# A change to a kernel

A Trainium2 kernel in Tile. Each change is traced through the code before it is run; then its result is given, and at the end why.

## The inputs

The reference program's inputs, by name, type and shape:

~~~text
x: float32 [4, 512, 512]
ctx_2048: float32 [4, 1024, 512]
mask_BxS2_bf1: bool [4, 1024]
L0_attn_wq_comp: float32 [512, 128]
L0_attn_wq_up: float32 [128, 2048]
L0_attn_wk: float32 [512, 128]
L0_attn_wv: float32 [512, 128]
L0_attn_q_norm_w: float32 [128]
L0_attn_k_norm_w: float32 [128]
L0_attn_sink_logit: float32 [16]
L0_attn_out_w1: float32 [4, 512, 512]
L0_attn_out_w2: float32 [2048, 512]
L0_xattn_Wq: float32 [512, 512]
L0_xattn_Wk: float32 [512, 128]
L0_xattn_Wv: float32 [512, 128]
L0_xattn_Wo: float32 [512, 512]
L0_ffn_w_gate: float32 [2048, 512]
L0_ffn_w_up: float32 [2048, 512]
L0_ffn_w_down: float32 [512, 2048]
~~~

## The kernel

This version passes the check below. Parts that the changes do not touch are left out, as marked.

~~~python
import math
from contextlib import ExitStack
import numpy as np
import concourse.bass as bass
import concourse.tile as tile
from concourse import mybir
from concourse.bass import ts
from concourse.masks import make_identity
from concourse._compat import with_exitstack
F32 = mybir.dt.float32
F32R = mybir.dt.float32r
BF16 = mybir.dt.bfloat16
U32 = mybir.dt.uint32
U8 = mybir.dt.uint8
AF = mybir.ActivationFunctionType
ALU = mybir.AluOpType
AX = mybir.AxisListType
PSUM = bass.MemoryType.PSUM
P = 128
B, T, D = 4, 512, 512
NT = B * T // P
QT = T // P
DC = D // P
G = 4
HG = 4
HEADS = G * HG
KEYS = 1024
KT = KEYS // P
DH = 32
FF = 2048
FC = FF // P
LN_EPS = 1e-5
RMS_EPS = 1e-6
Q_EPS = 1e-5
NEG = -1e30
FAR = -(2.0 ** 100)
MAGIC = 12582912.0
HAD_SCALE = float(np.float32(1.0 / np.sqrt(FF)))
R_POS, R_OFF, R_TOP = 3 * DH, 3 * DH + 2, 3 * DH + 3
# ... lines 40 to 47 left out
):
    nc = tc.nc
    const = ctx.enter_context(tc.tile_pool(name="const", bufs=1))
    resid = ctx.enter_context(tc.tile_pool(name="resid", bufs=1))
    small = ctx.enter_context(tc.tile_pool(name="small", bufs=4))
    xres = resid.tile([P, NT, D], F32, name="xres")
    for t in range(QT):
        nc.sync.dma_start(out=xres[:, t, :], in_=x[0, ts(t, P)])
    ident = const.tile([P, P], F32, name="ident")
    make_identity(nc, ident)
    ident_b = const.tile([P, P], BF16, name="ident_b")
    nc.vector.tensor_copy(ident_b, ident)
    neghalf = const.tile([P, QT], F32, name="neghalf")
    nc.gpsimd.memset(neghalf, -0.5)
    least = const.tile([P, 2, QT], F32, name="least")
    nc.gpsimd.memset(least[:, 0], LN_EPS)
    nc.gpsimd.memset(least[:, 1], Q_EPS)
    def power_neg_half(dst, src):
        nc.gpsimd.tensor_tensor(dst, src, neghalf[:, :src.shape[1]], ALU.pow)
    def row_stats(t0, n):
        stats = small.tile([P, QT, 6], F32, name="stats", bufs=2)
        mv = small.tile([P, QT, 2], F32, name="mv")
        for i in range(n):
            nc.vector.bn_stats(stats[:, i, :], xres[:, t0 + i, :])
            nc.vector.bn_aggr(mv[:, i, :], stats[:, i, :])
        return mv
    def layernorm_stats(t0, n):
        mv = row_stats(t0, n)
        veps = small.tile([P, QT], F32, name="veps")
        rstd = small.tile([P, QT], F32, name="rstd")
        nc.vector.tensor_scalar(veps[:, :n], mv[:, :n, 1], LN_EPS, None, ALU.add)
        power_neg_half(rstd[:, :n], veps[:, :n])
        return mv, rstd
    def norm_of(t0, n):
        mv = row_stats(t0, n)
        veps, rstd, shift = (
            small.tile([P, QT], F32, name=name, bufs=1) for name in ("veps2", "rstd2", "shift")
# ... lines 85 to 93 left out
    def norm_rows(dst, t, i, rstd, shift):
        nc.scalar.activation(
            dst, xres[:, t, :], AF.Identity, bias=shift[:, i:i + 1], scale=rstd[:, i:i + 1]
        )
    def normalize(dst, t, i, mv, rstd):
        nc.vector.tensor_scalar(
            dst, xres[:, t, :], mv[:, i, 0:1], rstd[:, i:i + 1], ALU.subtract, ALU.mult
        )
    def transpose_rows(pool, src, dst, tag="tr", copy=None):
        ps = pool.tile([P, DC, P], F32, tag=tag, name="tr_ps")
        for c in range(DC):
            nc.tensor.transpose(ps[:, c, :], src[:, ts(c, P)], ident)
        (copy or nc.scalar.copy)(dst, ps)
    dram = ctx.enter_context(tc.tile_pool(name="dram", bufs=1, space=bass.MemoryType.DRAM))
    ternary = {
        "g": dram.tile([P, DC, FF], BF16, name="tern_g"),
        "u": dram.tile([P, DC, FF], BF16, name="tern_u"),
        "d": dram.tile([P, FC, D], BF16, name="tern_d"),
    }
    steps = const.tile([P, 3], F32, name="steps")
    magic = const.tile([P, 3], F32, name="magic")
    for i, value in enumerate((MAGIC, MAGIC + 127.0, 127.0)):
        nc.gpsimd.memset(magic[:, i:i + 1], value)
    xw = ctx.enter_context(tc.tile_pool(name="xw", bufs=1))
    cxp = ctx.enter_context(tc.tile_pool(name="cxp", bufs=2))
    wk_sb = xw.tile([P, DC, P], F32, name="wk_sb")
    wv_sb = xw.tile([P, DC, P], F32, name="wv_sb")
    wq_sb = xw.tile([P, HG, DC, P], F32, name="wq_sb")
    wo_sb = xw.tile([P, HG, D], F32, name="wo_sb")
    ones32 = xw.tile([P, DH], F32, name="ones32")
    nc.gpsimd.memset(ones32, 1.0)
    some_all = xw.tile([P, B], F32, name="some_all")
    key_rows = dram.tile([B, 2, KEYS], F32R, name="key_rows")
    query_rows = dram.tile([HG, 3, G, T], F32R, name="query_rows")
# ... lines 128 to 142 left out
    bank, values_pool = {}, {}
    def some_bank(shape, name):
        return bank["pool"].tile(shape, F32, tag=bank["tag"], name=name)
    def move(out, in_, by=None):
        (by or nc.sync).dma_start(out=out.bitcast(F32), in_=in_.bitcast(F32))
    def transpose4(src, dst, copy):
        ps = some_bank([P, DC, P], "tr_ps")
        for c in range(DC):
            nc.tensor.transpose(ps[:, c, :], src[:, ts(c, P)], ident)
        copy(dst, ps)
    class KeysValues:
        def __init__(self, b):
            self.b, self.cxT, self.kH = b, {}, {}
            self.kL = bx.tile([P, KEYS], F32R, name="kL", bufs=2)
            self.cx = self.load(0)
        def load(self, quarter):
            cxs = []
            for i in range(2):
                cx = cxp.tile([P, D], F32, name="cx")
                at = (2 * quarter + i) * P
                nc.sync.dma_start(out=cx, in_=context[self.b, at:at + P])
                cxs.append(cx)
            return cxs
        def turn(self, quarter):
            self.cxT[quarter] = bx.tile([P, DC, 2 * P], F32, name="cxT", bufs=2)
            for i, cx in enumerate(self.cx):
                transpose4(
                    cx, self.cxT[quarter][:, :, ts(i, P)],
                    nc.vector.tensor_copy if i % 2 else nc.scalar.copy,
                )
            if quarter < 3:
                self.cx = self.load(quarter + 1)
        def keys(self, quarter):
# ... lines 176 to 182 left out
            if quarter % 2 == 0:
                self.kH[half] = bx.tile([P, T], F32R, tag="t", name="kH", bufs=3)
# ... lines 185 to 190 left out
        def send(self, half, by=None):
            ks, at = kss[self.b % 2], ts(half, T)
            for r, src in ((0, self.kH[half]), (2 * DH, self.kH[half]), (DH, self.kL[:, at])):
                for g in range(G):
                    move(ks[r:r + DH, g, at], src[g * DH:(g + 1) * DH, :], by)
        def rows(self):
            ks = kss[self.b % 2]
            for r, n, of in ((R_POS, 2, 0), (R_OFF, 1, 1)):
                for i in range(n):
                    move(
                        ks[r + i:r + i + 1, :, :],
                        key_rows[self.b:self.b + 1, of].unsqueeze(1).to_broadcast([1, G, KEYS]),
                        nc.gpsimd,
                    )
        def values(self, quarter):
            if quarter == 0:
                self.va = values_pool["bp"].tile([P, KT, P], F32, name="va", bufs=2)
            v_ps = some_bank([P, 2, P], "v_ps")
            for i in range(2):
                for c in range(DC):
                    nc.tensor.matmul(
                        v_ps[:, i, :], lhsT=self.cxT[quarter][:, c, ts(i, P)], rhs=wv_sb[:, c, :],
                        start=(c == 0), stop=(c == DC - 1),
                    )
            nc.scalar.copy(self.va[:, 2 * quarter:2 * quarter + 2, :], v_ps)
    def rows_of(b):
        hT = bx.tile([P, DC, T], F32, name="h2T")
# ... lines 218 to 220 left out
        for i in range(QT + 1):
            if i < QT:
                h = bx.tile([P, D], F32, name="h2", bufs=2)
# ... lines 224 to 228 left out
    def queries(m, half):
        b, hh = divmod(m, HG)
        if half == 0:
            qHs[m] = bx.tile([P, T], F32R, tag="t", name="qH", bufs=3)
            qLs[m] = bx.tile([P, T], F32R, name="qL", bufs=3)
        qH, qL, at = qHs[m], qLs[m], ts(half, 2 * P)
# ... lines 235 to 244 left out
    def send_queries(m, by=None):
        qs = qss[m % HG]
        for r, src in ((0, qHs[m]), (DH, qHs[m]), (2 * DH, qLs[m])):
            for g in range(G):
                move(qs[r:r + DH, g, :], src[g * DH:(g + 1) * DH, :], by)
    def scale_of(amax, factor):
        inv = small.tile([P, QT], F32, tag="qinv", name="qinv")[:, :amax.shape[1]]
        nc.vector.reciprocal(inv, amax)
        nc.vector.tensor_scalar(inv, inv, 128.0 * factor, None, ALU.mult)
        return inv
    def quantize(dst, src, inv):
        nc.scalar.activation(src, src, AF.Identity, bias=magic[:, 0:1], scale=inv)
        nc.scalar.activation(dst, src, AF.Relu, bias=magic[:, 1:2], scale=-1.0)
    def take_back(dst, src):
        nc.scalar.activation(dst, src, AF.Identity, bias=magic[:, 2:3], scale=-1.0)
    xqTs, sgus = {}, {}
    sgu_all = const.tile([P, 2, NT], F32, name="sgu_all")
    def ffn_rows(t0, n, pool, tags, bufs, places):
        rstd, shift = norm_of(t0, n)
        yield
        h = pool.tile([P, n, D], F32, tag=tags[0], name="h3", bufs=bufs[0])
# ... lines 266 to 268 left out
        peaks = small.tile([P, 2, QT], F32, name="peaks", bufs=1)
        nc.scalar.copy(peaks[:, 1], least[:, 1])
        for i in range(n):
            nc.vector.tensor_reduce(
                peaks[:, 0, i:i + 1], h[:, i, :], AX.X, ALU.max, apply_absolute_value=True
            )
        amax, inv = (small.tile([P, QT], F32, name=name, bufs=1) for name in ("amax1", "inv1"))
# ... lines 276 to 284 left out
        xq = pool.tile([P, n, D], BF16, tag=tags[1], name="xq", bufs=bufs[1])
# ... lines 286 to 290 left out
        for i0 in range(0, n, 2):
            yield
            ps = bank["pool"].tile([P, 2, DC, P], BF16, tag=bank["tag"], name="xq_ps")
            for i in range(2):
                for c in range(DC):
                    nc.tensor.transpose(ps[:, i, c, :], xq[:, i0 + i, ts(c, P)], ident_b)
            to = places(i0)
            take_back(to, ps)
            for i in range(2):
                xqTs[t0 + i0 + i] = to[:, i]
    def butterfly(src, dst, n):
        a, o = (
            z.rearrange("p (n two s) i -> p n two (s i)", two=2, s=1 << n) for z in (src, dst)
        )
        nc.vector.tensor_tensor(o[:, :, 0, :], a[:, :, 0, :], a[:, :, 1, :], ALU.add)
        nc.vector.tensor_tensor(o[:, :, 1, :], a[:, :, 0, :], a[:, :, 1, :], ALU.subtract)
    class Tile:
        def __init__(self, t):
            self.t, self.u_ps, self.sl = t, {}, {}
        def gated_mm(self, n):
            if n == 0:
                self.mid = bw.tile([P, FC, P], F32, tag="qs3", name="mid")
            g_ps = gup.tile([P, 512], F32, tag="gu", name="g_ps")
            u_ps = gup.tile([P, 512], F32, tag="gu", name="u_ps")
            for acc, w in ((g_ps, wT["g"]), (u_ps, wT["u"])):
                for c in range(DC):
                    nc.tensor.matmul(
                        acc, lhsT=xqTs[self.t][:, c, :], rhs=w[c][:, ts(n, 512)],
                        start=(c == 0), stop=(c == DC - 1),
                    )
            self.u_ps[n], self.sl[n] = u_ps, cxp.tile([P, 512], F32, tag="cx", name="sl")
            nc.scalar.activation(self.sl[n], g_ps, AF.Silu, scale=sgus[self.t][:, 0:1])
        def gated_mul(self, n):
            u_ps, sl = self.u_ps[n], self.sl[n]
            nc.vector.scalar_tensor_tensor(
                self.mid[:, 4 * n:4 * n + 4, :], u_ps.rearrange("p (f i) -> p f i", i=P),
                sgus[self.t][:, 1:2], sl.rearrange("p (f i) -> p f i", i=P), ALU.mult, ALU.mult
            )
        def first(self, half):
            if half == 0:
                self.mix = bw.tile([P, FC, P], F32, tag="qs2", name="mix")
            butterfly(self.mid[:, ts(half, 8), :], self.mix[:, ts(half, 8), :], 0)
        def turn(self, q):
            if q == 0:
                self.mT = {}
            self.mT[q] = c2.tile([P, 4, P], F32, name="mT")
            transpose_rows(
                ctr, self.mix[:, 4 * q:4 * q + 4, :].rearrange("p f i -> p (f i)"), self.mT[q]
            )
        def inner(self, q):
            if q == 0:
                self.y = [
                    c1.tile([P, FC, P], F32, name=f"y{i}", bufs=2) for i in range(2)
                ]
            y_ps = cmm.tile([P, 4, P], F32, tag="mm", name="y_ps")
            for k in range(4):
                nc.tensor.matmul(
                    y_ps[:, k, :], lhsT=self.mT[q][:, k, :], rhs=had, start=True, stop=True
                )
            nc.scalar.copy(self.y[0][:, 4 * q:4 * q + 4, :], y_ps)
        def outer(self, n):
            butterfly(self.y[(n + 1) % 2], self.y[n % 2], n)
        def peak(self):
            self.yf = self.y[1].rearrange("p f i -> p (f i)")
            amax = small.tile([P, 1], F32, tag="amax2", name="amax2")
            nc.vector.tensor_reduce(amax, self.yf, AX.X, ALU.max, apply_absolute_value=True)
            nc.vector.tensor_scalar(amax, amax, HAD_SCALE, Q_EPS, ALU.mult, ALU.max)
            inv = scale_of(amax, HAD_SCALE)
            self.sd = small.tile([P, 1], F32, tag="sd", name="sd")
            nc.vector.tensor_tensor(self.sd, steps[:, 2:3], amax, ALU.mult)
            self.inv2 = inv
        def by_vector(self, half):
            return self.t == NT - 1 and half == 1
        def quantize(self, half):
            if half == 0:
                self.yq = c2.tile([P, FF], BF16, name="yq")
                self.yqT = c2.tile([P, FC, P], BF16, name="yqT")
            at = ts(half, FF // 2)
            yq, yf = self.yq[:, at], self.yf[:, at]
            if self.by_vector(half):
                nc.vector.tensor_scalar(yf, yf, self.inv2, MAGIC, ALU.mult, ALU.add)
                nc.vector.tensor_scalar(yq, yf, MAGIC + 127.0, MAGIC, ALU.min, ALU.subtract)
            else:
                quantize(yq, yf, self.inv2)
        def back(self, q):
            ps = cmm.tile([P, 8, P], BF16, tag="mm", name="yq_ps")
            for k in range(8):
                nc.tensor.transpose(ps[:, k, :], self.yq[:, ts(8 * q + k, P)], ident_b)
            if self.by_vector(q):
                nc.vector.tensor_copy(self.yqT[:, 8 * q:8 * q + 8, :], ps)
            else:
                take_back(self.yqT[:, 8 * q:8 * q + 8, :], ps)
        def down(self):
            self.d_ps = cdp.tile([P, D], F32, name="d_ps") if self.t != NT - 2 else \
                gup.tile([P, D], F32, tag="gu", name="d_ps")
            for f in range(FC):
                nc.tensor.matmul(
                    self.d_ps, lhsT=self.yqT[:, f, :], rhs=wT["d"][f],
                    start=(f == 0), stop=(f == FC - 1),
                )
        def result(self):
            res = c2.tile([P, D], F32, name="res")
            nc.vector.scalar_tensor_tensor(
                res, self.d_ps, self.sd, xres[:, self.t, :], ALU.mult, ALU.add
            )
            b, i = divmod(self.t, QT)
            nc.sync.dma_start(out=out[b, i * P:(i + 1) * P, :], in_=res)
    with tc.tile_pool(name="aw", bufs=1) as aw, tc.tile_pool(name="akv", bufs=2) as akv, \
            tc.tile_pool(name="a2", bufs=2) as a2, \
            tc.tile_pool(name="aq", bufs=1, space=PSUM) as qp, \
            tc.tile_pool(name="asc", bufs=1, space=PSUM) as scp, \
            tc.tile_pool(name="af", bufs=2, space=PSUM) as fp:
        early, late = ExitStack(), ExitStack()
        ap = early.enter_context(tc.tile_pool(name="ap", bufs=2, side="right"))
        wqc_sb = aw.tile([P, DC, P], F32, name="wqc_sb")
        nc.sync.dma_start(out=wqc_sb, in_=wq_comp.rearrange("(c p) n -> p c n", p=P))
        wkv_sb = aw.tile([P, DC, 2 * P], F32, name="wkv_sb")
        nc.sync.dma_start(out=wkv_sb[:, :, 0:P], in_=wk.rearrange("(c p) n -> p c n", p=P))
        nc.sync.dma_start(out=wkv_sb[:, :, P:2 * P], in_=wv.rearrange("(c p) n -> p c n", p=P))
        cos_sb = aw.tile([P, QT, 64], F32, name="cos_sb")
        nc.sync.dma_start(out=cos_sb, in_=c_cos.rearrange("(t p) n -> p t n", p=P))
        sin_sb = aw.tile([P, QT, 64], F32, name="sin_sb")
        nc.sync.dma_start(out=sin_sb, in_=c_sin.rearrange("(t p) n -> p t n", p=P))
        kq_col = aw.tile([P, 2], F32, name="kq_col")
        nc.sync.dma_start(out=kq_col[:, 0:1], in_=k_norm_w.rearrange("(p o) -> p o", o=1))
        nc.sync.dma_start(out=kq_col[:, 1:2], in_=q_norm_w.rearrange("(p o) -> p o", o=1))
        kw_col = aw.tile([P, 1], F32, name="kw_col")
        nc.vector.scalar_tensor_tensor(
            kw_col, kq_col[:, 0:1], 1.0 / math.sqrt(P), kq_col[:, 1:2], ALU.mult, ALU.mult
        )
        wqu_sb = aw.tile([P, HEADS * P], F32, name="wqu_sb")
        nc.sync.dma_start(out=wqu_sb, in_=wq_up)
        sink_sb = aw.tile([P, HEADS], F32, name="sink_sb")
        nc.sync.dma_start(out=sink_sb, in_=sink.partition_broadcast(P))
        nsink_sb = aw.tile([P, HEADS], F32, name="nsink_sb")
        nc.vector.tensor_scalar(nsink_sb, sink_sb, -1.0, None, ALU.mult)
        older = aw.tile([P, P], F32, name="older")
        nc.gpsimd.memset(older, 0.0)
        nc.gpsimd.affine_select(
            out=older, in_=older, compare_op=ALU.is_ge, fill=1.0, base=0,
            pattern=[[-1, P]], channel_multiplier=1,
        )
        older_t = aw.tile([P, P], F32, name="older_t")
        nc.gpsimd.memset(older_t, 1.0)
        nc.gpsimd.affine_select(
            out=older_t, in_=older_t, compare_op=ALU.is_gt, fill=0.0, base=0,
            pattern=[[-1, P]], channel_multiplier=1,
        )
        newer_t = aw.tile([P, P], F32, name="newer_t")
        nc.gpsimd.memset(newer_t, 0.0)
        nc.gpsimd.affine_select(
            out=newer_t, in_=newer_t, compare_op=ALU.is_gt, fill=1.0, base=0,
            pattern=[[-1, P]], channel_multiplier=1,
        )
        neg_sb = aw.tile([P, P], F32, name="neg_sb")
        nc.gpsimd.memset(neg_sb, NEG)
        def heads(ap):
            return ap.unsqueeze(1).to_broadcast([P, HG, P])
        def of_tile(t, qt):
            return lambda lo, hi: t[:, qt, lo:hi].unsqueeze(1).to_broadcast([P, HG, hi - lo])
        def of_tiles(t, i0, n):
            return lambda lo, hi: t[:, i0:i0 + n, lo:hi]
        def rope(dst, src, n, cos, sin):
            sq = a2.tile([P, n, P], F32, tag="sq", name="sq", bufs=1)
            nc.scalar.activation(sq, src, AF.Square)
            nc.scalar.copy(dst[:, :, 64:P], src[:, :, 64:P])
            ra = a2.tile([P, n, 64], F32, tag="ra", name="ra", bufs=1)
            rb = a2.tile([P, n, 64], F32, tag="rb", name="rb", bufs=1)
            nc.vector.tensor_tensor(ra, src[:, :, 0:64], cos(0, 64), ALU.mult)
            nc.vector.tensor_tensor(rb[:, :, 0:32], src[:, :, 32:64], sin(0, 32), ALU.mult)
            nc.vector.tensor_tensor(rb[:, :, 32:64], src[:, :, 0:32], sin(32, 64), ALU.mult)
            nc.vector.tensor_tensor(dst[:, :, 0:64], ra, rb, ALU.add)
            ss = small.tile([P, HG], F32, tag="ss", name="ss")
            nc.vector.tensor_reduce(ss[:, :n], sq, AX.X, ALU.add)
            nc.vector.tensor_scalar(ss[:, :n], ss[:, :n], 1.0 / P, RMS_EPS, ALU.mult, ALU.add)
            rs = small.tile([P, HG], F32, tag="rs", name="rs")
            power_neg_half(rs[:, :n], ss[:, :n])
            return rs
        made = {}
        def before(b):
            hT = ap.tile([P, DC, T], F32, name="hT", bufs=1)
            at_once = 1 if b == 0 else QT
            for i in range(QT):
                if i % at_once == 0:
                    mv, rstd = layernorm_stats(b * QT + i, at_once)
                h = ap.tile([P, D], F32, name="h", bufs=1) if b else a2.tile([P, D], F32, tag="q", name="h")
                normalize(h, b * QT + i, i % at_once, mv, rstd)
                if b:
                    yield
                transpose_rows(fp, h, hT[:, :, ts(i, P)], tag="f")
                if b == 0:
                    yield
            qc_ps = fp.tile([P, T], F32, tag="f", name="qc_ps")
            for c in range(DC):
                nc.tensor.matmul(
                    qc_ps, lhsT=wqc_sb[:, c, :], rhs=hT[:, c, :], start=(c == 0), stop=(c == DC - 1)
                )
                if c == 1:
                    yield
            qcT = akv.tile([P, T], F32, name="qcT")
            nc.scalar.copy(qcT, qc_ps)
            yield
            v = akv.tile([P, QT, P], F32, name="v")
            kn = ap.tile([P, QT, P], F32, name="kn", bufs=1)
            for i0 in (0, 2):
                kv_ps = fp.tile([P, 2, 2 * P], F32, tag="f", name="kv_ps")
                for i in range(2):
                    for c in range(DC):
                        nc.tensor.matmul(
                            kv_ps[:, i, :], lhsT=hT[:, c, ts(i0 + i, P)], rhs=wkv_sb[:, c, :],
                            start=(c == 0), stop=(c == DC - 1),
                        )
                    if i == 0:
                        yield
                nc.scalar.copy(v[:, i0:i0 + 2, :], kv_ps[:, :, P:2 * P])
                rs = rope(
                    kn[:, i0:i0 + 2, :], kv_ps[:, :, 0:P], 2,
                    of_tiles(cos_sb, i0, 2), of_tiles(sin_sb, i0, 2),
                )
                nc.gpsimd.tensor_tensor(
                    kn[:, i0:i0 + 2, :], kn[:, i0:i0 + 2, :],
                    rs[:, :2].unsqueeze(2).to_broadcast([P, 2, P]), ALU.mult,
                )
                yield
            ktr = fp.tile([P, QT, P], F32, tag="f", name="ktr")
            for i in range(QT):
                nc.tensor.transpose(ktr[:, i, :], kn[:, i, :], ident)
            kT = akv.tile([P, T], F32, name="kT")
            nc.vector.tensor_scalar(
                kT, ktr.rearrange("p t k -> p (t k)"), kw_col, None, ALU.mult
            )
            made[b] = qcT, kT, v
            yield
        wf = aw.tile([P, HEADS, D], F32, name="wf")
        def fold():
            w2s = {}
            def turned(n):
                g, h = divmod(n, HG)
                if h == 0:
                    w2s[g] = ap.tile([P, DC, D], F32, name="w2")
                    nc.sync.dma_start(
                        out=w2s[g], in_=out_w2[g * D:(g + 1) * D].rearrange("(c p) o -> p c o", p=P)
                    )
                w1 = ap.tile([P, D], F32, name="w1")
                nc.sync.dma_start(out=w1, in_=out_w1[g, ts(h, P)])
                w1T = ap.tile([P, DC, P], F32, name="w1T")
                transpose_rows(fp, w1, w1T, tag="y", copy=nc.vector.tensor_copy)
                return w1T
            w1T = turned(0)
            yield
            for n in range(HEADS):
                after = turned(n + 1) if n + 1 < HEADS else None
                f_ps = fp.tile([P, D], F32, tag="y", name="f_ps")
                for c in range(DC):
                    nc.tensor.matmul(
                        f_ps, lhsT=w1T[:, c, :], rhs=w2s[n // HG][:, c, :],
                        start=(c == 0), stop=(c == DC - 1),
                    )
                    yield
                nc.scalar.copy(wf[:, n, :], f_ps)
                w1T = after
        def project(t, attnT):
            y = fp.tile([P, D], F32, tag="y", name="y")
            for h in range(HEADS):
                nc.tensor.matmul(
                    y, lhsT=attnT[:, h, :], rhs=wf[:, h, :], start=(h == 0), stop=(h == HEADS - 1)
                )
                yield
            nc.vector.tensor_tensor(xres[:, t, :], y, xres[:, t, :], ALU.add)
        def ternary_weights():
            ones = aw.tile([P, 1], F32, name="ones")
            nc.gpsimd.memset(ones, 1.0)
            invs = aw.tile([P, 3], F32, name="invs")
            def chunk(n, k):
                raw = ap.tile([P, 4, 512], F32, tag="w2", name="raw")
                w = (w_gate, w_up, w_down)[n]
                of = w[:, ts(k, 512)] if n == 2 else w[ts(k, 512)]
                nc.sync.dma_start(out=raw, in_=of.rearrange("(r p) n -> p r n", p=P))
                return raw
            for n in range(3):
                part = small.tile([P, 8], F32, tag="part", name="part", bufs=1)
                for k in range(4):
                    raw = chunk(n, k)
                    for h in range(2):
                        nc.vector.tensor_reduce(
                            part[:, 2 * k + h:2 * k + h + 1], raw[:, 2 * h:2 * h + 2, :], AX.XY, ALU.add,
                            apply_absolute_value=True,
                        )
                    yield
                tot_ps = fp.tile([P, 8], F32, tag="f", name="tot_ps")
                nc.tensor.matmul(
                    tot_ps, lhsT=ones.to_broadcast([P, P]), rhs=part, start=True, stop=True
                )
                mean = small.tile([P, 1], F32, tag="mean", name="mean", bufs=1)
                nc.vector.tensor_reduce(mean, tot_ps, AX.X, ALU.add)
                nc.vector.tensor_scalar(mean, mean, 1.0 / (FF * D), Q_EPS, ALU.mult, ALU.max)
                nc.vector.tensor_scalar(steps[:, n:n + 1], mean, 1.0 / 128.0, None, ALU.mult)
                nc.vector.reciprocal(invs[:, n:n + 1], mean)
            def half_chunk(n, k, h):
                raw = ap.tile([P, 2, 512], F32, tag="w2", name="raw")
                w = (w_gate, w_up, w_down)[n]
                of = w[h * 2 * P:(h + 1) * 2 * P, ts(k, 512)] if n == 2 else \
                    w[k * 512 + h * 2 * P:k * 512 + (h + 1) * 2 * P]
                nc.scalar.dma_start(out=raw, in_=of.rearrange("(r p) n -> p r n", p=P))
                return raw
            for n, dst in enumerate(ternary.values()):
                for k in range(4):
                    tern = ap.tile([P, 4, 512], BF16, name="tern", bufs=1)
                    for h in range(2):
                        r = half_chunk(n, k, h)
                        nc.vector.tensor_scalar(r, r, invs[:, n:n + 1], -1.0, ALU.mult, ALU.max)
                        nc.vector.tensor_scalar(r, r, 1.0, MAGIC, ALU.min, ALU.add)
                        nc.vector.tensor_scalar(
                            tern[:, 2 * h:2 * h + 2, :], r, MAGIC, None, ALU.subtract
                        )
                        yield
                    for c0 in (0, 2):
                        st = ap.tile([P, 2, 512], BF16, tag="w1", name="wst")
                        for r in range(4):
                            nc.sync.dma_start_transpose(
                                out=st[:, :, ts(r, P)], in_=tern[:, r, ts(c0 // 2, 2 * P)]
                            )
                        to = dst[:, 4 * k + c0:4 * k + c0 + 2, :] if n == 2 else \
                            dst[:, c0:c0 + 2, ts(k, 512)]
                        nc.sync.dma_start(out=to, in_=st)
                    yield
        def mask_rows():
            rows = ap.tile([B, 2, KEYS], F32R, tag="hT", name="rows", bufs=1)
            both = rows.bitcast(F32)
            mask_u8 = ap.tile([B, KEYS], U8, tag="h", name="mask_u8", bufs=1)
# ... lines 621 to 623 left out
            some = small.tile([B, 1], F32, name="some", bufs=1)
            nc.vector.tensor_copy(both[:, 1], mask_u8)
            nc.vector.tensor_reduce(some, both[:, 1], AX.X, ALU.max)
            nc.vector.tensor_scalar(both[:, 1], both[:, 1], 1.0, -FAR, ALU.subtract, ALU.mult)
            nc.vector.tensor_scalar(rows, both, some, None, ALU.mult)
            yield
            move(key_rows, rows)
            rows = ap.tile([HG * 3, G, T], F32R, tag="hT", name="rows", bufs=1)
# ... lines 632 to 634 left out
            yield
            nc.gpsimd.tensor_copy(rows, rows.bitcast(F32))
            yield
            move(query_rows.rearrange("h r g t -> (h r) g t"), rows)
            some_ps = fp.tile([P, B], F32, tag="f", name="some_ps")
            nc.tensor.matmul(
                some_ps, lhsT=some.to_broadcast([B, P]), rhs=ident[:B, :B], start=True, stop=True
            )
            nc.vector.tensor_copy(some_all, some_ps)
            yield
        class Unit:
            def __init__(self, n):
                self.t, self.g = divmod(n, G)
                self.b, self.qt = divmod(self.t, QT)
            def queries(self):
                q_ps = qp.tile([P, HG, P], F32, tag="q", name="q_ps")
                nc.tensor.matmul(
                    q_ps, lhsT=made[self.b][0][:, ts(self.qt, P)], rhs=wqu_sb[:, ts(self.g, HG * P)],
                    start=True, stop=True,
                )
                self.q = a2.tile([P, HG, P], F32, name="q")
                self.rs = rope(self.q, q_ps, HG, of_tile(cos_sb, self.qt), of_tile(sin_sb, self.qt))
            def turn(self):
                tr = qp.tile([P, HG, P], F32, tag="q", name="qtr")
                for h in range(HG):
                    nc.tensor.transpose(tr[:, h, :], self.q[:, h, :], ident)
                self.qT = a2.tile([P, HG, P], F32, name="qT", bufs=1)
                nc.scalar.copy(self.qT, tr)
            def scores(self):
                g, qt, kT = self.g, self.qt, made[self.b][1]
                sc = scp.tile([P, HG, 2 * P], F32, name="sc")
                first = 1 if qt == 0 else 0
                for h in range(HG):
                    nc.tensor.matmul(
                        sc[:, h, first * P:], lhsT=self.qT[:, h, :],
                        rhs=kT[:, (qt - 1 + first) * P:(qt + 1) * P], start=True, stop=True,
                    )
                s = a2.tile([P, HG, P], F32, name="s")
                nc.scalar.copy(s, sc[:, :, P:2 * P])
                nc.vector.copy_predicated(
                    s, heads(older.bitcast(U32)), heads(neg_sb) if qt == 0 else sc[:, :, 0:P]
                )
                nm = small.tile([P, HG], F32, tag="nm", name="nm")
                nc.vector.tensor_reduce(nm, s, AX.X, ALU.max, negate=True)
                nc.vector.tensor_tensor(nm, nm, self.rs, ALU.mult)
                nc.vector.tensor_tensor(nm, nm, nsink_sb[:, ts(g, HG)], ALU.min)
                es = small.tile([P, HG], F32, tag="es", name="es")
                nc.vector.tensor_tensor(es, nm, sink_sb[:, ts(g, HG)], ALU.add)
                self.s, self.nm, self.es = s, nm, es
            def weights(self):
                s, nm, es = self.s, self.nm, self.es
                self.p = a2.tile([P, HG, P], F32, name="p")
                den = small.tile([P, HG], F32, tag="den", name="den")
# ... lines 688 to 692 left out
                nc.scalar.activation(es, es, AF.Exp)
                nc.vector.tensor_tensor(den, den, es, ALU.add)
                nc.vector.reciprocal(den, den)
                nc.gpsimd.tensor_tensor(
                    self.p, self.p, den.unsqueeze(2).to_broadcast([P, HG, P]), ALU.mult
                )
            def turn_weights(self):
                ptr = qp.tile([P, HG, P], F32, tag="p", name="ptr")
                for h in range(HG):
                    nc.tensor.transpose(ptr[:, h, :], self.p[:, h, :], ident)
                self.pT = a2.tile([P, 2, HG, P], F32, name="pT", bufs=1)
                nc.vector.tensor_tensor(self.pT[:, 1], ptr, heads(newer_t), ALU.mult)
                if self.qt > 0:
                    nc.vector.tensor_tensor(self.pT[:, 0], ptr, heads(older_t), ALU.mult)
            def values(self):
                v, qt = made[self.b][2], self.qt
                av = qp.tile([P, HG, P], F32, tag="p", name="av")
                nc.tensor.matmul(av, lhsT=v[:, qt, :], rhs=self.pT[:, 1], start=True, stop=(qt == 0))
                if qt > 0:
                    nc.tensor.matmul(
                        av, lhsT=v[:, qt - 1, :], rhs=self.pT[:, 0], start=False, stop=True
                    )
                if self.g == 0:
                    while self.t - 3 in behind:
                        fill(1)
                    attnTs[self.t] = a2.tile([P, HEADS, P], F32, name="attnT", bufs=3)
                nc.scalar.copy(attnTs[self.t][:, ts(self.g, HG), :], av)
                if self.g == G - 1:
                    behind[self.t] = project(self.t, attnTs.pop(self.t))
        attnTs, behind = {}, {"fold": fold()}
        def fill(n):
            for _ in range(n):
                while behind:
                    first = next(iter(behind))
                    if next(behind[first], "end") != "end":
                        break
                    del behind[first]
        with tc.manual_schedule(engines={mybir.EngineType.PE, mybir.EngineType.Activation}):
            for i, _ in enumerate(before(0)):
                if i >= 5:
                    fill(2)
            units = [Unit(n) for n in range(NT * G)]
            def first_rows():
# ... lines 736 to 757 left out
            for n in range(len(units) + 2):
                if n == len(units) - 3:
# ... lines 760 to 762 left out
                    bx = late.enter_context(tc.tile_pool(name="bx", bufs=1, side="right"))
                    bank.update(pool=fp, tag="f")
                    first = KeysValues(0)
                    prep = first_rows()
                if n % (QT * G) == 0 and n // (QT * G) + 1 < B:
                    soon = before(n // (QT * G) + 1)
                many = "fold" in behind
                if n < len(units):
                    units[n].turn()
                if 1 <= n <= len(units):
                    units[n - 1].weights()
                fill(2)
                if n + 1 < len(units):
                    units[n + 1].queries()
                next(soon, None)
                if n < len(units):
                    units[n].scores()
                fill(2 if many else 1)
                if not many and n >= len(units) - 1:
                    next(prep, None)
                if n >= 2:
                    units[n - 2].values()
                fill(1 if many else 1 + n % 2)
                if not many:
                    next(prep, None)
                fill(1 if many else 0)
                if 1 <= n <= len(units):
                    units[n - 1].turn_weights()
                fill(1 if many else 0)
                if n == QT * G:
                    cross_weights()
# ... lines 794 to 796 left out
            for _ in prep:
                pass
            while behind:
                fill(1)
    bw = ctx.enter_context(tc.tile_pool(name="bw", bufs=1))
    wT = {}
    def ternary_load(which):
        if which == "u":
            wT[which] = []
            for i in range(2):
                w = bw.tile([P, DC // 2, FF], BF16, tag=f"qs{i}", name=f"w_u{i}")
                nc.sync.dma_start(out=w, in_=ternary[which][:, 2 * i:2 * i + 2, :])
                wT[which] += [w[:, 0], w[:, 1]]
        else:
            shape, tag = ([P, DC, FF], "ks0") if which == "g" else ([P, FC, D], "ks1")
            w = bw.tile(shape, BF16, tag=tag, name=f"w_{which}")
            for n in range(4):
                at = ts(n, shape[1] // 4)
                nc.sync.dma_start(out=w[:, at], in_=ternary[which][:, at])
            wT[which] = [w[:, c] for c in range(shape[1])]
    with tc.tile_pool(name="b1", bufs=1) as b1, \
            tc.tile_pool(name="b2", bufs=2) as b2, \
            tc.tile_pool(name="bp", bufs=6) as bp, \
            tc.tile_pool(name="bsm", bufs=3, space=PSUM) as smp, \
            tc.tile_pool(name="bo", bufs=1, space=PSUM) as op:
        scores_pool = ExitStack()
        stp = scores_pool.enter_context(tc.tile_pool(name="bst", bufs=2, space=PSUM, side="right"))
        bank.update(pool=smp, tag="sm")
        values_pool["bp"] = b2
        for n in range(2):
            kss.append(bw.tile([P, G, KEYS], F32R, name=f"ks{n}"))
        for hh in range(HG):
            qss.append(bw.tile([P, G, T], F32R, name=f"qs{hh}"))
        send_queries(0)
        first.rows()
        for hh in range(HG):
            if hh == 1:
                first.send(0, nc.gpsimd)
            move(qss[hh][R_POS:R_OFF + 1, :, :], query_rows[hh], nc.gpsimd)
        ones_row = query_rows[0, 2].rearrange("g t -> (g t)")[0:KEYS].partition_broadcast(2)
        for n in range(2):
            for g in range(G):
                move(kss[n][R_TOP:R_TOP + 2, g, :], ones_row, nc.gpsimd)
        def row_max(m, i):
            b, hh = divmod(m, HG)
            hf, g, qt = i // 16, i // 4 % 4, i % 4
            s_ps = smp.tile([P, T], F32, tag="sm", name="s_ps")
            nc.tensor.matmul(
                s_ps, lhsT=qss[hh][0:R_TOP, g, ts(qt, P)], rhs=kss[b % 2][0:R_TOP, g, ts(hf, T)],
                start=True, stop=True,
            )
            nc.vector.tensor_reduce(nms[m][:, qt, g, hf:hf + 1], s_ps, AX.X, ALU.max, negate=True)
        parts = small.tile([2 * G, 2], F32, name="parts", bufs=1)
        nc.vector.tensor_reduce(
            parts[:, 0:1], ident[:2 * G, 0:2 * G].rearrange("p (g h) -> p g h", h=2)[:, :, 1],
            AX.X, ALU.add,
        )
        nc.vector.tensor_scalar(parts[:, 1:2], parts[:, 0:1], -2.0, 1.0, ALU.mult, ALU.add)
        def merge(m):
            full = small.tile([P, QT, G, 2], F32, tag="nm3", name="nm3", bufs=2)
            both = nms[m].rearrange("p q g h -> p (q g) h").unsqueeze(2)
            nc.vector.tensor_reduce(
                full.rearrange("p q g h -> p (q g) h"), both.to_broadcast([P, QT * G, 2, 2]),
                AX.X, ALU.min,
            )
            nms[m] = full
        def shift(m):
            ps = smp.tile([2 * G, T], F32, tag="sm", name="nm_ps")
            for qt in range(QT):
                nc.tensor.transpose(
                    ps[:, ts(qt, P)], nms[m][:, qt].rearrange("p g h -> p (g h)"), ident
                )
            nmT = bx.tile([2 * G, T], F32R, tag="t", name="nmT", bufs=3)
            nc.scalar.copy(nmT, ps)
            nc.scalar.activation(
                nmT.bitcast(F32), nmT.bitcast(F32), AF.Copy, scale=parts[:, 1:2]
            )
            nc.vector.scalar_tensor_tensor(
                nmT, ps, parts[:, 0:1], nmT.bitcast(F32), ALU.mult, ALU.add
            )
            for g in range(G):
                move(qss[m % HG][R_TOP:R_TOP + 2, g, :], nmT[2 * g:2 * g + 2, :])
        def scores(m, kt, i):
            b, hh = divmod(m, HG)
            ks = kss[b % 2]
            st = stp.tile([P, 2, T], F32, name="st")
            for g in (2 * i, 2 * i + 1):
                nc.tensor.matmul(
                    st[:, g % 2, :], lhsT=ks[0:R_TOP + 2, g, ts(kt, P)],
                    rhs=qss[hh][0:R_TOP + 2, g, :], start=True, stop=False,
                )
            return st
        def weights(m, kt, sts):
# ... lines 890 to 897 left out
            for st in sts:
                p = bp.tile([P, 2, T], F32, name="p2")
                nc.scalar.activation(p, st, AF.Exp)
                ps.append(p)
            if kt == 1:
                sums[m] = [b1.tile([P, 2, T], F32, name=f"sum{i}") for i in range(2)]
# ... lines 904 to 910 left out
        def weigh(m, kt, ps):
            va = batches[m // HG].va
            if kt == 0:
                accs[m] = op.tile([P, T], F32, name="o_ps")
# ... lines 915 to 920 left out
            if kt == KT - 1:
                oTs[m] = b2.tile([P, T], F32, name="oT")
                nc.scalar.copy(oTs[m], accs[m])
        def divide(m, ps):
            den = smp.tile([P, T], F32, tag="sm", name="den")
            terms = [sums[m]] if m < SETS - 1 else [ps, sums[m]]
            for of in terms:
                for g in range(G):
                    nc.tensor.matmul(
                        den[g * DH:(g + 1) * DH, :], lhsT=ones32, rhs=of[g // 2][:, g % 2, :],
                        start=(of is terms[0]), stop=(of is terms[-1]),
                    )
            recs[m] = bx.tile([P, T], F32, tag="t", name="rec", bufs=3)
            nc.scalar.copy(recs[m], den)
        def spread(m):
            sums_to, sums_of[m] = (
                dram.tile([G, T], F32, name=f"sums_{w}", bufs=2) for w in ("to", "of")
            )
            nc.sync.dma_start(
                out=sums_to, in_=recs[m].rearrange("(g d) t -> g d t", d=DH)[:, 0, :]
            )
            recs[m] = bx.tile([P, G * T // P], F32, name="spread")
            nc.sync.dma_start(
                out=recs[m], in_=sums_to.rearrange("g (a b) -> (g a) b", b=G * T // P)
            )
        def reciprocals(m):
            nc.vector.reciprocal(recs[m], recs[m])
            nc.sync.dma_start(
                out=sums_of[m].rearrange("g (a b) -> (g a) b", b=G * T // P), in_=recs[m]
            )
            recs[m] = bx.tile([P, T], F32, tag="t", name="rec", bufs=3)
            for g in range(G):
                nc.sync.dma_start(
                    out=recs[m][g * DH:(g + 1) * DH, :], in_=sums_of[m][g].partition_broadcast(DH)
                )
        def quotients(m):
            nc.gpsimd.tensor_tensor(oTs[m], oTs[m], recs[m], ALU.mult)
        def quotient(m, qt):
            rec, o = recs[m][:, ts(qt, P)], oTs[m][:, ts(qt, P)]
            nc.vector.reciprocal(rec, rec)
            nc.vector.tensor_tensor(o, o, rec, ALU.mult)
        def output(m, qts, sets=1):
            for qt in qts:
                y_ps = smp.tile([P, D], F32, tag="sm", name="xo_ps")
                for n in range(m, m + sets):
                    nc.tensor.matmul(
                        y_ps, lhsT=oTs[n][:, ts(qt, P)], rhs=wo_sb[:, n % HG, :],
                        start=(n == m), stop=(n == m + sets - 1),
                    )
                t = m // HG * QT + qt
                nc.vector.tensor_tensor(xres[:, t, :], y_ps, xres[:, t, :], ALU.add)
        nms, sums, accs, oTs, recs, sums_of = ({} for _ in range(6))
        SETS = B * HG
        extra = {}
        def plan(step, what, *args):
            extra.setdefault(step, []).append(lambda: what(*args))
        batches = {0: first}
        def side_work(b, what, quarter):
            if b not in batches:
                batches[b] = KeysValues(b)
                batches[b].rows()
            getattr(batches[b], what)(quarter)
            if what == "keys" and quarter % 2:
                batches[b].send(quarter // 2)
        def side_queries(m, half):
            if half == 0:
                nms[m] = small.tile([P, QT, G, 2], F32, tag="nm2", name="nm2", bufs=2)
            queries(m, half)
            if half == 1:
                send_queries(m)
# ... lines 991 to 1008 left out
        def side_rows(pair):
            def place(i0):
                if "to" not in row_steps:
                    row_steps["to"] = xw.tile([P, 2 * QT, DC, P], BF16, tag="wq_sb", name="xqT")
                return row_steps["to"][:, 2 * pair - 4:2 * pair - 2]
            if pair not in row_steps:
                if pair < 2:
                    xqT = xw.tile([P, 2, DC, P], BF16, tag=("wk_sb", "wv_sb")[pair], name="xqT")
# ... lines 1017 to 1026 left out
        with tc.manual_schedule(engines={mybir.EngineType.PE}):
            nms[0] = small.tile([P, QT, G, 2], F32, tag="nm2", name="nm2", bufs=2)
# ... lines 1029 to 1078 left out
            gup = ctx.enter_context(tc.tile_pool(name="cgu", bufs=4, space=PSUM, side="right"))
# ... lines 1080 to 1094 left out
    with tc.tile_pool(name="c1", bufs=1) as c1, \
            tc.tile_pool(name="c2", bufs=2) as c2, \
            tc.tile_pool(name="ctr", bufs=1, space=PSUM) as ctr, \
            tc.tile_pool(name="cdp", bufs=1, space=PSUM) as cdp, \
            tc.tile_pool(name="cmm", bufs=2, space=PSUM) as cmm, \
# ... lines 1100 to 1102 left out
        had = c1.tile([P, P], F32, name="had")
        nc.scalar.dma_start(out=had, in_=c_had)
        class Nothing:
            def __getattr__(self, name):
                return lambda *args: None
        def tile_at(t):
            return tiles[t] if 0 <= t < NT else Nothing()
        last_xqT = c1.tile([P, QT, DC, P], BF16, name="xqT")
# ... lines 1111 to 1114 left out
        bank.update(pool=cmm, tag="mm")
# ... lines 1116 to 1173 left out
_INS = [
# ... lines 1175 to 1179 left out
def kernel(**inputs):
# ... lines 1181 to 1187 left out
    for name, a in {**given, **_shape_constants()}.items():
        a = np.ascontiguousarray(a)
        arrays[f"in_{name}"] = a
        args.append(
            nc.dram_tensor(f"in_{name}", a.shape, mybir.dt.from_np(a.dtype), kind="ExternalInput").ap()
        )
    args.append(nc.dram_tensor("out_0", (B, T, D), F32, kind="ExternalOutput").ap())
# ... lines 1195 to 1199 left out
~~~

## The check

Each version is built for the chip and then run in the instruction-level simulator with its race detector on. The run must end, and the outputs must be finite and agree with the reference within bounds. A version can fail by a data race, a semaphore race, a deadlock, NaN or inf, wrong values, a read of memory that it has not written, or a refusal by the build. The simulator fills memory that was never written with NaN and refuses most reads of bytes that still belong to an earlier tile. Tile gives a tile its slot at its first write; tiles of one tag take their slots in the order in which the code first writes them, while other ready work may be reordered; a deadlock over slots is found when the kernel is built. The race detector takes semaphore waits and drains, with what follows from them, as order. Queue order serves between TensorE's matmuls and transposes, except in the row-tile case below; on another engine it does not order a compute instruction's write after an earlier compute instruction's read, whatever the distance. It also counts as data races, when nothing orders them, two engines on one PSUM bank and 32-partition quadrant, reads included; two matmuls from different row tiles of one tiling mode into one bank and quadrant; and two Pool instructions in which different Q7 cores both read or both write the same 16 partitions, the cores being counted from each operand's start partition. A wait on an engine's compute instruction covers its earlier compute instructions. Most reads of SBUF or PSUM bytes last written under another tensor's name are refused, padding included.

## Change 1, to the kernel above

~~~diff
--- before.py
+++ after.py
@@ -411,7 +411,7 @@
         nc.sync.dma_start(out=cos_sb, in_=c_cos.rearrange("(t p) n -> p t n", p=P))
         sin_sb = aw.tile([P, QT, 64], F32, name="sin_sb")
         nc.sync.dma_start(out=sin_sb, in_=c_sin.rearrange("(t p) n -> p t n", p=P))
-        kq_col = aw.tile([P, 2], F32, name="kq_col")
+        kq_col = aw.tile([P, 3], F32, name="kq_col")
         nc.sync.dma_start(out=kq_col[:, 0:1], in_=k_norm_w.rearrange("(p o) -> p o", o=1))
         nc.sync.dma_start(out=kq_col[:, 1:2], in_=q_norm_w.rearrange("(p o) -> p o", o=1))
         kw_col = aw.tile([P, 1], F32, name="kw_col")
@@ -430,19 +430,16 @@
             out=older, in_=older, compare_op=ALU.is_ge, fill=1.0, base=0,
             pattern=[[-1, P]], channel_multiplier=1,
         )
-        older_t = aw.tile([P, P], F32, name="older_t")
-        nc.gpsimd.memset(older_t, 1.0)
-        nc.gpsimd.affine_select(
-            out=older_t, in_=older_t, compare_op=ALU.is_gt, fill=0.0, base=0,
-            pattern=[[-1, P]], channel_multiplier=1,
-        )
         newer_t = aw.tile([P, P], F32, name="newer_t")
         nc.gpsimd.memset(newer_t, 0.0)
         nc.gpsimd.affine_select(
             out=newer_t, in_=newer_t, compare_op=ALU.is_gt, fill=1.0, base=0,
             pattern=[[-1, P]], channel_multiplier=1,
         )
-        neg_sb = aw.tile([P, P], F32, name="neg_sb")
+        either_t = aw.tile([P, P], F32, name="either_t")
+        nc.vector.tensor_copy(either_t[0:64], newer_t[0:64])
+        nc.vector.tensor_scalar(either_t[64:P], newer_t[64:P], -1.0, 1.0, ALU.mult, ALU.add)
+        neg_sb = kq_col[:, 2:3]
         nc.gpsimd.memset(neg_sb, NEG)
         def heads(ap):
             return ap.unsqueeze(1).to_broadcast([P, HG, P])
@@ -672,7 +669,7 @@
                 s = a2.tile([P, HG, P], F32, name="s")
                 nc.scalar.copy(s, sc[:, :, P:2 * P])
                 nc.vector.copy_predicated(
-                    s, heads(older.bitcast(U32)), heads(neg_sb) if qt == 0 else sc[:, :, 0:P]
+                    s, heads(older.bitcast(U32)), neg_sb.unsqueeze(1).to_broadcast([P, HG, P]) if qt == 0 else sc[:, :, 0:P]
                 )
                 nm = small.tile([P, HG], F32, tag="nm", name="nm")
                 nc.vector.tensor_reduce(nm, s, AX.X, ALU.max, negate=True)
@@ -701,17 +698,32 @@
                 for h in range(HG):
                     nc.tensor.transpose(ptr[:, h, :], self.p[:, h, :], ident)
                 self.pT = a2.tile([P, 2, HG, P], F32, name="pT", bufs=1)
-                nc.vector.tensor_tensor(self.pT[:, 1], ptr, heads(newer_t), ALU.mult)
+                nc.vector.tensor_tensor(
+                    self.pT[:, 1], ptr, heads(either_t if self.qt > 0 else newer_t), ALU.mult
+                )
                 if self.qt > 0:
-                    nc.vector.tensor_tensor(self.pT[:, 0], ptr, heads(older_t), ALU.mult)
+                    for at in (slice(0, 64), slice(64, P)):
+                        nc.vector.tensor_tensor(
+                            self.pT[at, 0, :, at], ptr[at, :, at], self.pT[at, 1, :, at],
+                            ALU.subtract,
+                        )
             def values(self):
                 v, qt = made[self.b][2], self.qt
                 av = qp.tile([P, HG, P], F32, tag="p", name="av")
-                nc.tensor.matmul(av, lhsT=v[:, qt, :], rhs=self.pT[:, 1], start=True, stop=(qt == 0))
+                if self.g == 0 and qt > 0:
+                    mixed[0] = a2.tile([P, P], F32, name="mixed", bufs=1)
+                    nc.gpsimd.tensor_copy(mixed[0][0:64], v[0:64, qt])
+                    nc.gpsimd.tensor_copy(mixed[0][64:P], v[64:P, qt - 1])
+                nc.tensor.matmul(
+                    av, lhsT=mixed[0] if qt > 0 else v[:, 0, :], rhs=self.pT[:, 1],
+                    start=True, stop=(qt == 0),
+                )
                 if qt > 0:
-                    nc.tensor.matmul(
-                        av, lhsT=v[:, qt - 1, :], rhs=self.pT[:, 0], start=False, stop=True
-                    )
+                    for at, of in ((slice(0, 64), qt - 1), (slice(64, P), qt)):
+                        nc.tensor.matmul(
+                            av[:, :, at], lhsT=v[at, of, :], rhs=self.pT[at, 0, :, at],
+                            start=False, stop=True,
+                        )
                 if self.g == 0:
                     while self.t - 3 in behind:
                         fill(1)
@@ -719,7 +731,7 @@
                 nc.scalar.copy(attnTs[self.t][:, ts(self.g, HG), :], av)
                 if self.g == G - 1:
                     behind[self.t] = project(self.t, attnTs.pop(self.t))
-        attnTs, behind = {}, {"fold": fold()}
+        attnTs, behind, mixed = {}, {"fold": fold()}, {}
         def fill(n):
             for _ in range(n):
                 while behind:
~~~

### Trace

1. The diff, hunk by hunk.
- Hunk 1: `kq_col` grows from [P,2] to [P,3].
- Hunk 2: `older_t` is removed. `either_t` [P,P] is new, written by VectorE in two partition halves. `neg_sb` becomes `kq_col[:, 2:3]`.
- Hunk 3: for qt == 0, the data operand of `copy_predicated` is `neg_sb` broadcast from [P,1,1] to [P,HG,P].
- Hunk 4, `turn_weights`: `pT[:, 1]` uses `either_t` for qt > 0. Only two 64×64 diagonal blocks of `pT[:, 0]` are written, from `ptr` (PSUM, tag "p").
- Hunk 4, `values`: new tile `mixed` (bufs=1), filled by GpSimd. The one accumulating matmul into `av` becomes two with K=64, at partitions 0:64 and 64:128.
- Hunk 5: the `mixed` dict is created.

2. Mask values. With `channel_multiplier=1` and `pattern=[[-1, P]]`, the tested value is partition − column, and the fill goes where the test fails. `newer_t[k,q]` starts at 0, keeps 0 where k > q, and is 1 where k ≤ q. The removed `older_t` was 1 where k > q, so it equalled 1 − `newer_t`. `either_t` is `newer_t` on rows 0:64. On rows 64:128 it is `newer*(-1)+1`, the old `older_t`. The two writes cover all 128 rows before any `turn_weights` reads them. Each op has one SBUF input, starting at the same partition as its output (0 or 64). Tile orders these reads after the GpSimd `affine_select` that writes `newer_t`.

3. `neg_sb`. Is column 2 written before it is read? `nc.gpsimd.memset(neg_sb, NEG)` writes it under the name `kq_col`. `kw_col` reads only columns 0 and 1, which the two DMAs fill. The broadcast expands two size-1 dims to HG=4 and P=128, giving the value NEG everywhere, as before. In this `copy_predicated` the SBUF inputs `older` and `kq_col` both start at partition 0, so the start-partition comparison of the back end is met.

4. Mathematics for qt > 0. The wanted sum is, for each q, the sum over k ≤ q of v[k,qt]·p plus the sum over k > q of v[k,qt−1]·p.
- First matmul: `mixed` rows 0:64 hold v[qt], against mask k ≤ q. Rows 64:128 hold v[qt−1], against mask k > q.
- Still missing: rows k < 64 with k > q (older tile), and rows k ≥ 64 with k ≤ q (newer tile).
- k < 64 and k > q forces q < 63, so the block is [0:64, 0:64]. `ptr − pT[:,1]` there is p·(k > q), paired with `of = qt - 1`. That matches.
- k ≥ 64 and k ≤ q forces q ≥ 64, so the block is [64:128, 64:128]. `ptr − p·(k > q)` is p·(k ≤ q), paired with `of = qt`. That matches too.
- Spot check at k=10, q=100: newer tile, first matmul, v[10,qt]. At k=100, q=10: older tile, first matmul, v[100,qt−1]. The subtraction p − p·{0,1} is exact.

The values are right.

5. Unwritten reads. `pT[:, 0]` is written only on `[at, 0, :, at]`, and the matmuls read exactly `self.pT[at, 0, :, at]`. For qt == 0 no part of `pT[:, 0]` is touched. The subtract has one PSUM input (`ptr`) and one SBUF input, both at partition 0 or both at 64. VectorE is the only reader of `ptr`. The same-engine read of `pT[at, 1]` after its write is a tracked dependency, and Tile places that wait.

6. Lifetime of `mixed`. Units n = 4..7 have t=1, qt=1. `values` of n=4 (g=0) writes `mixed`, and n = 5, 6, 7 read the same `mixed[0]`. Unit n=8 allocates the next tile, whose write waits for the matmul of n=7. That matmul was issued earlier and depends on nothing from n=8, so no cycle forms over the slot. Units 16..19 (qt=0) use `v[:, 0, :]`. The last tile, n = 60..63, repeats the pattern with b=3, qt=3. `v` has 2 slots in `akv`, unchanged.

7. The GpSimd pair. The first copy reads `v[0:64, qt]` and writes `mixed[0:64]`. The second reads `v[64:128, qt-1]` and writes `mixed[64:128]`. Counting cores from each operand's start, both use cores 0–3. Between the two copies the partition ranges are disjoint, so no 16 partitions are shared. Across tiles, the copies for qt+1 also touch partitions 0:64 and 64:128 of `v` and `mixed`, again with cores 0–3 for each range. Other GpSimd instructions on `v` do not appear in the printed lines, since `v` is written by `nc.scalar.copy`. Among these copies, no two cores meet on one group of 16 partitions.

8. Accumulation bits in `av`. `av` is [128, 4, 128] fp32, 2048 bytes per partition, exactly one bank. The first matmul has `start=True` and writes all 512 columns on all 128 partitions, so every written-bit is set. The two later matmuls have `start=False` and add onto columns h·128+0..63 and h·128+64..127. By these bits the accumulation is sound.

9. Row tiles. The loop `for at, of in ((slice(0, 64), qt - 1), (slice(64, P), qt))` issues two consecutive matmuls.
- First: `lhsT=v[0:64, qt-1, :]`, `rhs` at partitions 0:64, K=64, M=128.
- Second: `lhsT=v[64:128, qt, :]`, `rhs` at partitions 64:128, K=64, M=128.

The Trainium skill, "TensorE: Matmul & The Clock Gate", states that the row tile position follows the start partition of the SBUF operands, and that matmuls in distinct row groups run concurrently. These two are therefore row tiles 0 and 64 of one 64-row tiling mode. Both write `av[:, :, at]`: partitions 0..127, all four quadrants, in the one bank of step 8. Do disjoint columns save them? The Trainium skill, "PSUM — Partial Sum Buffer", states that different row tiles must not access one bank at once, and that two such writes into one bank and quadrant raise a collision. Guarding goes by bank and quadrant, not by address.

10. Does anything order the pair? Tile gives two TensorE instructions queue order only, and the check excludes queue order across row tiles. A wait on the second matmul could only come from its inputs. `pT[64:128, 0]` is written by VectorE in `turn_weights`, and `v` by ScalarE in `before`. Neither producer follows the first 64-row matmul, so such a wait implies nothing about its completion. No drain or other instruction stands between them in the loop. The pair is unordered, first at unit n=4 (t=1, g=0), and then in each of the 48 units with qt > 0.

11. Remaining places. Space moves little: `older_t` (512 B) is swapped for `either_t`, `neg_sb` frees 512 B, and `mixed` adds 512 B. Removing `older_t` drops only its own waits. Parts of `weights` and `first_rows` are left out, and no finding rests on them.

12. Weighing. Masks, values, written bytes, slots and operand starts all close. A fault that remains is the two 64-row matmuls from different row tiles into the single `av` bank, present on every schedule from unit 4 onward. The forecast is a data race reported as a PSUM bank conflict.

Verdict before the run: it fails with a data race (chance of passing: 10 in 100).

### Result

The version failed with a data race.

~~~text
PsumBankConflict: PSUM bank conflict (core 0): PE WRITE(av_991) and the earlier PE WRITE(av_991) both use PSUM bank 1, partitions 0-31, and nothing orders them: the earlier instruction is PE instruction #275 and engine PE is only synchronized with PE instructions through #268. PSUM collision: two Tensor Engine matmuls from different row tiles (stationary operands at SBUF partitions 0 and 64, tiling mode 64x128) write the same PSUM bank quadrant (partitions 0-127 and 0-127) without ordering. The PE array runs different row tiles of one tiling mode concurrently; on trn2 this is NRT error 1004 (PSUM_COLLISION) at 4 or more fp32 columns per matmul and silently wrong sums at 1-2 columns.
Prior Instruction I-996 :  PE Matmult out=[dt.float32@av_991_set:[[512, 128], [128, 4], [1, 64]]] in=[dt.float32@pT_905_set:[[1024, 64], [128, 4], [1, 64]], dt.float32@v_259_set:[[512, 64], [1, 128]]] start_tensor_calc=False stop_tensor_calc=True tile_size=(64, 128) tile_position=(0, 0) 
Current Instruction I-997 :  PE Matmult out=[dt.float32@av_991_set+64:[[512, 128], [128, 4], [1, 64]]] in=[dt.float32@pT_905_set+65600:[[1024, 64], [128, 4], [1, 64]], dt.float32@v_259_set+32896:[[512, 64], [1, 128]]] start_tensor_calc=False stop_tensor_calc=True tile_size=(64, 128) tile_position=(64, 0)  update:S[PE_49]+=4
~~~

## Why change 1 failed

Another version passed the same check. Against the failing version:

~~~diff
--- before.py
+++ after.py
@@ -709,26 +709,31 @@
                         )
             def values(self):
                 v, qt = made[self.b][2], self.qt
-                av = qp.tile([P, HG, P], F32, tag="p", name="av")
                 if self.g == 0 and qt > 0:
                     mixed[0] = a2.tile([P, P], F32, name="mixed", bufs=1)
                     nc.gpsimd.tensor_copy(mixed[0][0:64], v[0:64, qt])
                     nc.gpsimd.tensor_copy(mixed[0][64:P], v[64:P, qt - 1])
-                nc.tensor.matmul(
-                    av, lhsT=mixed[0] if qt > 0 else v[:, 0, :], rhs=self.pT[:, 1],
-                    start=True, stop=(qt == 0),
-                )
+                avs = [
+                    pool.tile([P, HG, 64], F32, tag=tag, name="av")
+                    for pool, tag in ((qp, "p"), (fp, "f"))
+                ]
+                halves = slice(0, 64), slice(64, P)
+                for av, at in zip(avs, halves):
+                    nc.tensor.matmul(
+                        av, lhsT=mixed[0] if qt > 0 else v[:, 0, :], rhs=self.pT[:, 1, :, at],
+                        start=True, stop=(qt == 0),
+                    )
                 if qt > 0:
-                    for at, of in ((slice(0, 64), qt - 1), (slice(64, P), qt)):
+                    for av, at, of in zip(avs, halves, (qt - 1, qt)):
                         nc.tensor.matmul(
-                            av[:, :, at], lhsT=v[at, of, :], rhs=self.pT[at, 0, :, at],
-                            start=False, stop=True,
+                            av, lhsT=v[at, of, :], rhs=self.pT[at, 0, :, at], start=False, stop=True
                         )
                 if self.g == 0:
                     while self.t - 3 in behind:
                         fill(1)
                     attnTs[self.t] = a2.tile([P, HEADS, P], F32, name="attnT", bufs=3)
-                nc.scalar.copy(attnTs[self.t][:, ts(self.g, HG), :], av)
+                for av, at in zip(avs, halves):
+                    nc.scalar.copy(attnTs[self.t][:, ts(self.g, HG), at], av)
                 if self.g == G - 1:
                     behind[self.t] = project(self.t, attnTs.pop(self.t))
         attnTs, behind, mixed = {}, {"fold": fold()}, {}
~~~

The loop `for at, of in ((slice(0, 64), qt - 1), (slice(64, P), qt))` issues two consecutive K=64 matmuls, I-996 at `tile_position=(0, 0)` and I-997 at `(64, 0)`. Both write `av`, 4·128·4 = 2048 bytes per partition, which is one bank, on partitions 0–127. The offsets of I-997 match the code at qt=1: `v` +32896 = 64·512 + 128, `pT` +65600 = 64·1024 + 64, `av` +64.

The deciding rule is in the message and in the Trainium skill, "PSUM — Partial Sum Buffer": different row tiles of one tiling mode run concurrently and must not write one bank and quadrant unordered, even on disjoint columns. PE was synchronized only through #268, while the earlier matmul is #275. The original pair into `av` had K=128, one row tile, so queue order sufficed.

The repair's `avs` takes one tile from `(qp, "p")` and one from `(fp, "f")`. Each 64-row matmul then has its own bank, shared only with a full-array matmul of another tiling mode, which the check accepts in queue order. This cures the reported collision.

A chip would be harmed: each matmul writes 4·64 = 256 fp32 columns, and message and skill page agree on error 1004 from 4 columns up. Neither version was run on a chip.

The trace in hindsight. The forecast was right. Step 9 decided it by placing the two K=64 matmuls on row tiles 0 and 64 over one bank, and step 10 showed that no wait orders them. The message confirms qt=1 and the older/newer pairing through its offsets; it does not name the unit, so n=4 is likely, being the first with qt > 0. The passing version keeps `either_t`, `neg_sb`, the subtractions and the GpSimd copies into `mixed`, which settles steps 2–6 for the check only. No step rested on left-out lines, and the trace named no second fault.

To carry over. When one matmul is split along K into slices whose operands start at different SBUF partitions, check the PSUM bank and quadrant of each output. Different row tiles of one tiling mode must not write one bank and quadrant without a wait or an explicit drain between them; disjoint columns of one bank are not enough.
